# A change to a kernel

A Trainium2 kernel in raw Bass. Each change is traced through the code before it is run; then its result is given, and at the end why.

## The inputs

From the reference program:

~~~python
kernel_name = 'mk_adaln_d2_jaxref_r4_f5d11f'
~~~

The reference program's inputs, by name, type and shape:

~~~text
L0_attn_x: float32 [8, 512, 256]
L0_attn_norm_w: float32 [256]
L0_attn_Wq: float32 [256, 256]
L0_attn_Wk: float32 [256, 256]
L0_attn_Wv: float32 [256, 256]
L0_attn_Wqf: float32 [16, 16]
L0_attn_Wkf: float32 [16, 16]
L0_attn_Wout: float32 [512, 256]
L0_ffn_W_r: float32 [256, 256]
L0_ffn_W_k: float32 [256, 256]
L0_ffn_W_v: float32 [256, 256]
L0_ffn_mu_r: float32 [256]
L0_ffn_mu_k: float32 [256]
L0_c: float32 [8, 256]
L0_wmod: float32 [256, 1536]
L1_attn_w_qkv: float32 [256, 768]
L1_attn_w_proj: float32 [256, 256]
L1_attn_b_proj: float32 [256]
L1_ffn_w1_w: float32 [1024, 256]
L1_ffn_w1_s: float32 [1024]
L1_ffn_w2_w: float32 [1024, 256]
L1_ffn_w2_s: float32 [1024]
L1_ffn_h1_w: float32 [1024, 1024]
L1_ffn_h1_s: float32 [1024]
L1_ffn_h2_w: float32 [1024, 1024]
L1_ffn_h2_s: float32 [1024]
L1_ffn_w3_w: float32 [256, 1024]
L1_ffn_w3_s: float32 [256]
L1_c: float32 [8, 256]
L1_wmod: float32 [256, 1536]
~~~

## The kernel

This version passes the check below. Parts that the changes do not touch are left out, as marked.

~~~python
from contextlib import ExitStack
from dataclasses import dataclass
import numpy as np
import concourse.bass as bass
from concourse import mybir
F32 = mybir.dt.float32
F32R = mybir.dt.float32r
ALU = mybir.AluOpType
ACT = mybir.ActivationFunctionType
AX = mybir.AxisListType
P = 128
B = 8
S = 512
D = 256
NT = S // P
ND = D // P
NH = 16
HD = D // NH
# ... lines 19 to 22 left out
NHID = HID // P
NMOD = 6
# ... lines 25 to 32 left out
R = 32
class Fill:
    def __init__(self, slot, nth, full, free):
        self.slot, self.nth, self.full, self.free, self.before = slot, nth, full, free, []
def tally(order, *names):
    count = {}
    for step in order:
        if step[0] in names:
# ... lines 41 to 54 left out
ATT_WIDTH = (512, 512, 256)
# ... lines 56 to 59 left out
class Layer:
    sync: object
    gpsimd: object
    vector: object
    scalar: object
    tensor: object
    signals: dict
class Kept:
    def __init__(self, nc, ctx):
        def sb(name, shape, dt=F32):
            return ctx.enter_context(nc.sbuf_tensor("c_" + name, shape, dt))
# ... lines 71 to 78 left out
        self.modT = sb("modT", [P, (NMOD + 1) * ND, B])
        self.flag = sb("flag", [1, 2], mybir.dt.int32)
# ... lines 81 to 86 left out
        self.room = {slot: self.ps[:, banks[0]] if len(banks) == 1 else self.ps[:, banks[0]:banks[-1] + 1] for slot, banks in ROOMS.items()}
        self.filled = {slot: ctx.enter_context(nc.semaphore(f"{slot}_full")) for slot in ROOMS}
# ... lines 89 to 94 stand in the diff
PROBS = 4
XR = 3
# ... lines 97 to 105 stand in the diff
    if step[0] == "lin":
        return (2.6, 2.6, 1.7)[step[2]]
    if step[0] == "win":
        return (2.9, 1.5)[step[2]]
    return HOLD0.get(step[0], 0.0)
def needs_layer0(step):
# ... lines 112 to 114 left out
    if name == "stats":
        return [(("last", b - XR, 1), 9.0)]
# ... lines 117 to 123 stand in the diff
        return [(("norm", b), 6.0)]
    if name == "qk":
        return [(("hT", b, 1), 1.4), (("rms", b), 0.5), (("again", QUADS * b - 1), 0.5), (("tk", QUADS * b - 1), 0.5)]
# ... lines 127 to 140 left out
    if name == "lh":
        return [(("lv", n, 2), 1.5)]
    if name == "win":
        return [(("again", n), 1.4)]
    if name == "wv":
# ... lines 146 to 157 stand in the diff
    if name == "out":
        return [(("turn", b, i), 1.4) for i in range(4)] + [(("xg", b), 5.5)]
# ... lines 160 to 166 stand in the diff
        nth = 2 * b + step[2]
# ... lines 168 to 180 stand in the diff
def order_layer0():
    chains = [[] for _ in CHAINS0]
    def queue(i, *steps):
        for step in steps:
# ... lines 185 to 201 stand in the diff
    def slot_for(step):
        name = step[0]
        if name in ("wm", "lin", "win"):
# ... lines 205 to 210 left out
    def ready(step):
# ... lines 212 to 219 left out
        if slot and not (step[0] in ("lv", "wv") and step[2]):
            at = max(at, free[slot])
        if step[0] in ("lin", "win") and len(ring) >= PROBS:
# ... lines 223 to 241 left out
        if step[0] in ("lin", "win"):
# ... lines 243 to 246 left out
def first_layer(nc, ctx, room_ctx, kept, plan, fills, x_in_dram, norm_w, Wq, Wk, Wv, Wqf, Wkf, Wout, W_r, W_k, W_v, mu_r, mu_k, c, wmod, x_mid, next_weights, rope):
# ... lines 248 to 251 left out
    def sb(name, shape, dt=F32):
        return room_ctx.enter_context(nc.sbuf_tensor("a_" + name, shape, dt))
    def sem(name):
        return ctx.enter_context(nc.semaphore("a_" + name))
# ... lines 256 to 260 left out
    ident = identr[:].bitcast(F32)
    bandr = sb("bandr", [P, 512], F32R)
    wqk = sb("wqk", [P, ND, 2 * D])
    wv = sb("wv", [P, ND, D])
# ... lines 265 to 270 left out
    hg = sb("hg", [P, 2, D])
    h = sb("h", [P, NT, D])
    sq = sb("sq", [P, D])
    hT = sb("hT", [P, ND, S])
# ... lines 275 to 280 left out
    raw_next = [sb(f"raw_next{i}", [P, HID]) for i in range(2)]
    staged = [sb(f"staged{i}", [P, 512]) for i in range(2)]
# ... lines 283 to 288 stand in the diff
    wrT = sb("wrT", [P, ND, D])
    wkT = sb("wkT", [P, ND, D])
# ... lines 291 to 293 left out
    modT = sb("modT", [P, NMOD * ND, B])
    ga = sb("ga", [P, D])
    gb = sb("gb", [P, D])
    x = sb("x", [P, XR, NT, D])
    stats = sb("stats", [P, 2, NT, 6])
# ... lines 299 to 304 left out
    xT = sb("xT", [P, ND, S + 2])
# ... lines 306 to 328 left out
    s_setup = sem("dve_setup_step")
    s_ready = sem("weights_ready")
# ... lines 331 to 336 stand in the diff
    w_placed = [sem(f"staged{i}_placed") for i in range(2)]
    lows_zero = sem("low_bits_zeroed")
    low_ready = sem("low_bits_reduced")
    next_x = sem("next_x_loaded")
    x_in = [sem(f"x{i}_loaded") for i in range(XR)]
    dve_step = sem("dve_own_result")
# ... lines 343 to 349 stand in the diff
    sumsq_ready = sem("sumsq_ready")
# ... lines 351 to 358 left out
    pv_done = sem("value_products_done")
    x1_ready = sem("x_after_attention_ready")
# ... lines 361 to 364 left out
    rg_ready = sem("gated_r_ready")
    ka_ready = sem("squared_k_ready")
    x_done = sem("x_half_done")
    x_sent = sem("x_half_sent")
    x_v = x_in_dram.rearrange("b (t p) d -> b p t d", p=P)
    out_v = x_mid.rearrange("b (t p) d -> b p t d", p=P)
    rows = "(k p) n -> p k n"
# ... lines 372 to 375 left out
    def sync(sp):
        sp.dma_start(x[:, 0], x_v[0]).then_inc(x_in[0], 16)
        sp.dma_start(wm, wmod.rearrange(rows, p=P)).then_inc(s_wm, 16)
        for dst, src in ((wqk[:, :, 0:D], Wq.rearrange(rows, p=P)), (wqk[:, :, D:2 * D], Wk.rearrange(rows, p=P)),
                         (wv[:], Wv.rearrange(rows, p=P)), (raw[:, 0], W_r.rearrange(rows, p=P)), (raw[:, 1], W_k.rearrange(rows, p=P)),
                         (raw[:, 2], W_v.rearrange(rows, p=P)), (wout[:], Wout.rearrange(rows, p=P))):
            sp.dma_start(dst, src).then_inc(s_w, 16)
        sp.wait_ge(s_diag, 1)
        for i, w in enumerate((Wqf, Wkf)):
            for e in range(4):
                sp.dma_start(blocks[e * R:e * R + HD, i, e * R:e * R + HD], w).then_inc(s_blocks, 16)
        for b in range(1, XR):
            sp.dma_start(x[:, b], x_v[b]).then_inc(x_in[b], 16)
        for k in range(ND):
            sp.dma_start(cT_next[:, k, :], c_next[:, k * P:(k + 1) * P].rearrange("b p -> p b"), allow_slow_non_contiguous=True).then_inc(next_loaded, 16)
            sp.dma_start(wm_next[k], wmod_next[k * P:(k + 1) * P, :]).then_inc(next_loaded, 16)
        for dst, src in ((kept.s12[:, 0], w1_s), (kept.s12[:, 1], w2_s), (kept.s12[:, 2], h1_s), (kept.s12[:, 3], h2_s),
                         (kept.s3b[:, 0], w3_s), (kept.s3b[:, 1], b_proj)):
            sp.dma_start(dst, src.rearrange("(k p) -> p k", p=P), allow_slow_non_contiguous=True).then_inc(next_loaded, 16)
        def load(i):
            name, m, r = CHUNKS[i]
            w = weight[name]
            if r == 1:
                sp.dma_start(raw_next[i % 2][:], w[m * P:(m + 1) * P, :]).then_inc(raw_loaded[i % 2], 16)
# ... lines 400 to 405 stand in the diff
                         (kept.cossin[:, 0], rope[0].rearrange("(t p) d -> p t d", p=P)),
                         (kept.cossin[:, 1], rope[1].rearrange("(t p) d -> p t d", p=P))):
            sp.dma_start(dst, src).then_inc(rest_loaded, 16)
        def run(step):
            name, b = step[:2]
            if name == "wt":
# ... lines 412 to 414 left out
                sp.wait_ge(w_staged, nth + 1)
                if name == "w3":
                    to = kept.turned[name].rearrange("p (k n) -> p k n", n=D)[:, 4 * half:4 * half + 4, m * P:(m + 1) * P]
                else:
                    to = kept.turned[name][:, HID * m + 512 * half:HID * m + 512 * half + 512].rearrange("p (k n) -> p k n", n=P)
                sp.dma_start(to, staged[nth % 2][:].rearrange("p (k n) -> p k n", n=P)).then_inc(w_placed[nth % 2], 16)
# ... lines 421 to 426 stand in the diff
                sp.dma_start(out_v[b, :, 2 * half:2 * half + 2], x[:, b % XR, 2 * half:2 * half + 2]).then_inc(x_sent, 16)
                if half and b + XR < B:
                    sp.wait_ge(x_sent, 32 * (b + 1))
                    sp.dma_start(x[:, b % XR], x_v[b + XR]).then_inc(x_in[b % XR], 16)
                if half and b == 3:
                    for i in range(3):
                        sp.dma_start(kept.x[:, i], out_v[i]).then_inc(next_x, 16)
        return run
    def gpsimd(pool):
# ... lines 436 to 474 left out
        def run(step):
# ... lines 476 to 480 left out
            elif name == "qk" and b and step[2] == 0:
                u = fills["again", QUADS * b - 1]
                pool.wait_ge(filled[u.slot], u.full)
                nc.gpsimd.memset(nat[:, :, 0, :, HD:HD + 1], 0.0).then_inc(spare_zero, 1)
# ... lines 485 to 491 stand in the diff
                link(nc.gpsimd.tensor_tensor(h[:], h[:], ga[:].unsqueeze(1).broadcast_to([P, NT, D]), ALU.mult))
                nc.gpsimd.tensor_tensor(x[:, b % XR], x[:, b % XR], h[:], ALU.add).then_inc(xg_ready, 1)
            elif name == "lin":
# ... lines 495 to 518 left out
    def vector(dve):
# ... lines 520 to 555 left out
        def arrive(step):
            u = fills[step]
            dve.wait_ge(filled[u.slot], u.full)
            return room[u.slot], freed[u.slot]
# ... lines 560 to 568 left out
        def divide(step, lin):
            here, free = arrive(step)
            g = step[1] % QUADS
            turn = step[1] % 2
# ... lines 573 to 576 left out
            src = here.rearrange("p (t h v) -> p t h v", t=NT, v=R)
# ... lines 578 to 592 left out
        def run(step):
# ... lines 594 to 603 left out
            elif name == "flag":
# ... lines 605 to 608 left out
                nc.vector.tensor_scalar(kept.flag[:, 0:1], lowT[:, 0:1], 0.0, None, ALU.is_gt).then_inc(free, 1)
            elif name == "mod":
                here, free = arrive(step)
                dve.wait_ge(next_loaded, 16 * (2 * ND + 6))
                nc.vector.tensor_copy(kept.modT[:, 0:NMOD * ND].rearrange("p v b -> p (v b)"), here[:, 0:NMOD * ND * B]).then_inc(free, 1)
                u = fills[step]
                dve.wait_ge(freed[u.slot], u.free)
                modulation_setup(nc, dve, link, kept.modT, sgn, mag)
# ... lines 617 to 622 stand in the diff
                dve.wait_ge(x_in[b % XR], 16 * (b // XR + 1))
# ... lines 624 to 630 stand in the diff
                    ins = nc.vector.scalar_tensor_tensor(h[:, t], x[:, b % XR, t], meanvar[:, 0, t, 0:1], hg[:, 0], ALU.subtract, ALU.mult)
                link(ins)
                dve.wait_ge(rstd_ready[0], b + 1)
                for t in range(NT):
                    nc.vector.scalar_tensor_tensor(h[:, t], h[:, t], rstd[:, 0, t:t + 1], hg[:, 1], ALU.mult, ALU.add).then_inc(h_ready, 1)
# ... lines 636 to 638 left out
            elif name == "v":
# ... lines 640 to 642 left out
                if b >= 2 and i == 0:
                    z = QUADS * (b - 1) - 1
                    dve.wait_ge(pv_done, max(summed["lv", z, 2], summed["wv", z, 1]))
                dve.wait_ge(rstd_ready[1], b + 1)
                nc.vector.tensor_tensor(va[:, b % 2, tiles, :, 0:HD], here.rearrange("p (t h d) -> p t h d", t=2, d=HD),
                                        rstd[:, 1, tiles].unsqueeze(2).unsqueeze(3).broadcast_to([P, 2, NH, HD]), ALU.mult).then_inc(va_ready, 1)
                dve.wait_ge(va_ready, 2 * b + i + 1)
                dve.sem_inc(free, 1)
# ... lines 651 to 669 left out
            elif name == "out":
# ... lines 671 to 675 left out
                dve.wait_ge(x1_ready, 2 * b + i + 1)
                dve.sem_inc(free, 1)
# ... lines 678 to 684 left out
            elif name == "xT" and step[2]:
                dve.wait_ge(xT_ready, 2 * b + 2)
                for i in range(2):
# ... lines 688 to 690 left out
                    for k in range(ND):
                        nc.vector.scalar_tensor_tensor(mix[:, i, k], xT[:, k, 1:S + 1], mu[:, i, k:k + 1], mix[:, i, k], ALU.mult, ALU.add).then_inc(mix_ready, 1)
            elif name == "r":
                i = step[2]
# ... lines 695 to 701 stand in the diff
                link(nc.vector.tensor_scalar(ka[:, step[2]], here, 0.0, None, ALU.max))
                dve.sem_inc(free, 1)
                nc.vector.tensor_tensor(ka[:, step[2]], ka[:, step[2]], ka[:, step[2]], ALU.mult).then_inc(ka_ready, 1)
            elif name == "last":
                i = step[2]
                tiles = slice(2 * i, 2 * i + 2)
                dve.wait_ge(rg_ready, 2 * b + i + 1)
                free = gated(step, rg[:, tiles], x[:, b % XR, tiles], x_done)
                dve.wait_ge(x_done, 2 * b + i + 1)
                dve.sem_inc(free, 1)
        return run
    def scalar(act):
        for k in range(ND):
            act.dma_start(cT[:, k, :], c[:, k * P:(k + 1) * P].rearrange("b p -> p b"), allow_slow_non_contiguous=True).then_inc(s_c, 16)
        for dst, src in ((normw[:], norm_w), (mu[:, 0], mu_r), (mu[:, 1], mu_k)):
            act.dma_start(dst, src.rearrange("(k p) -> p k", p=P), allow_slow_non_contiguous=True).then_inc(s_small, 16)
# ... lines 718 to 720 left out
        def arrive(step):
            u = fills[step]
            act.wait_ge(filled[u.slot], u.full)
            return room[u.slot], freed[u.slot]
        def weights_room(step):
            nth = weighted[step]
            if nth > PROBS:
                old = ("lv" if step_of[nth - PROBS][0] == "lin" else "wv",) + step_of[nth - PROBS][1:]
                act.wait_ge(pv_done, summed[old])
            return probs[:, nth % PROBS]
        step_of = {nth: step for step, nth in weighted.items()}
        def run(step):
# ... lines 733 to 736 left out
            elif name == "wt":
                here, free = arrive(step)
                nth = 2 * b + step[2]
                if nth >= 2:
                    act.wait_ge(w_placed[nth % 2], 16 * (nth // 2))
                nc.scalar.copy(staged[nth % 2][:], here).then_inc(w_staged, 1)
                act.wait_ge(w_staged, nth + 1)
# ... lines 744 to 764 stand in the diff
                if b:
                    act.wait_ge(var_ready[1], b)
# ... lines 767 to 772 left out
                act.sem_inc(sumsq_ready, 1)
            elif name == "hT":
                here, free = arrive(step)
                k = step[2]
                nc.scalar.copy(hT[:, k], here).then_inc(hT_ready, 1)
                act.wait_ge(hT_ready, 2 * b + k + 1)
                act.sem_inc(free, 1)
# ... lines 780 to 817 left out
            elif name in ("lv", "wv") and step[2] == (2 if name == "lv" else 1):
                lin = name == "lv"
# ... lines 820 to 847 left out
    def tensor(pe):
# ... lines 849 to 871 left out
        def take(step):
            u = fills[step]
            for last in u.before:
                pe.wait_ge(freed[last.slot], last.free)
            return room[u.slot], filled[u.slot]
# ... lines 877 to 881 left out
        def gate_rows(step, which):
            here, full_sem = take(step)
            for i, v in enumerate(which):
                for k in range(ND):
                    ins = nc.tensor.transpose(here[:, i * D + k * P:i * D + (k + 1) * P],
                                              modT[:, v * ND + k, step[1]:step[1] + 1].broadcast_to([P, P]), ident)
            ins.then_inc(full_sem, 1)
# ... lines 889 to 908 left out
        def turn_quad(step):
# ... lines 910 to 918 left out
            for t in range(NT):
                src = natk(t) if name == "tk" else natq(t)
# ... lines 921 to 958 left out
        def values(step):
# ... lines 960 to 968 left out
            for at, (kb, o, *_) in enumerate(ATT_FILLS[j] if name == "lv" else WIN_FILLS[j]):
                if name == "lv":
                    q, pitch, first = S - kb * P, ATT_WIDTH[j], o
                elif j:
                    q, pitch, first = 192, 192, 0
                else:
                    q, pitch, first = ((192, 192, 0), (192, 192, 768), (P, P, 1536))[at]
# ... lines 976 to 980 left out
        def heads_back(step):
            here, full_sem = take(step)
            lin = step[0] == "lh"
# ... lines 984 to 1004 left out
        def feed(step):
# ... lines 1006 to 1017 left out
            src, w = (mix[:, 0], wrT) if name == "r" else (ka, wvT)
# ... lines 1019 to 1023 left out
        def turn_weights(step):
            here, full_sem = take(step)
# ... lines 1026 to 1033 left out
        def modulate_next(step):
            here, full_sem = take(step)
            pe.wait_ge(next_silu, 1)
            for j in range(NMOD * ND):
# ... lines 1038 to 1043 stand in the diff
            nc.tensor.transpose(here[0:1, 0:P], low[:, 0:1], ident).then_inc(full_sem, 1)
        def run(step):
            name = step[0]
            if name == "wt":
                turn_weights(step)
            elif name == "mod":
                modulate_next(step)
            elif name == "flag":
# ... lines 1052 to 1061 stand in the diff
                turn_norm(step, xn, xn_ready)
            elif name in ("qk", "v"):
# ... lines 1064 to 1078 left out
            elif name == "turn":
                turn_result(step)
            elif name == "out":
                project_out(step)
# ... lines 1083 to 1094 stand in the diff
        return [(("norm", b), 2.0)]
    if name == "proj":
        t = step[2]
        return [(("hT", b), 2.0)] + ([(("proj", b, t - 2), 2.6)] if t >= 2 else [])
# ... lines 1099 to 1120 left out
        half, i = step[2:]
        return [(("xT", b), 3.5)] if i == 0 and half == 0 else [(("up", b, half, i - 2), 3.0)]
    if name in ("h1", "h2"):
        half, i, j = step[2:]
# ... lines 1125 to 1132 left out
def weave(clock, done, chains):
    chains = [list(chain) for chain in chains if chain]
    out = []
    ahead = {x for chain in chains for x in chain}
    def ready(x):
        layer, step = x
# ... lines 1139 to 1155 left out
def maxima(b, g):
    return [("max", b, g, j) for j in range(len(MAX_FILLS))] + [("again", b, g)]
def order_layer1(tail):
# ... lines 1159 to 1161 left out
    def window(*chains, beside=()):
        nonlocal clock
        clock, steps = weave(clock, done, [there(chain) for chain in chains] + [list(beside)])
        o.extend(steps)
    def hidden(b, half):
        return [(name, b, half, i, j) for name in ("h1", "h2") for i in range(4) for j in range(2)]
# ... lines 1168 to 1172 left out
    window([("stats", 0), ("norm", 0)] + projected(0) + [x for g in range(QUADS) for x in maxima(0, g)],
           weighted(0, 0) + [("heads", 0, 1)] + weighted(0, 2), [("ga", 0), ("stats", 1)], beside=[(0, step) for step in tail])
    window([("norm", 1), ("heads", 0, 3), ("turn", 0, 0), ("turn", 0, 1), ("out", 0, 0), ("out", 0, 1), ("xT", 0)], projected(1) + maxima(1, 0) + maxima(1, 1))
# ... lines 1176 to 1182 stand in the diff
    o += [(1, ("last", B - 1, 1, t)) for t in range(2)]
    assert len(set(o)) == len(o)
# ... lines 1185 to 1202 left out
def both_orders():
    first, slots, _ = order_layer0()
    cut = max(i for i, step in enumerate(first) if step[0] in ("lv", "lh", "wv", "wh", "wt", "flag")) + 1
    return [(0, step) for step in first[:cut]] + order_layer1(first[cut:]), slots
def fills_of(plan, slots):
    fills, users = ({}, {}), [[] for _ in range(8)]
    nth, full, free = ({slot: 0 for slot in ROOMS} for _ in range(3))
    for layer, step in plan:
# ... lines 1211 to 1217 stand in the diff
        free[slot] += 2 if name == "proj" else 1
        fill = fills[layer][step] = Fill(slot, nth[slot], full[slot], free[slot])
# ... lines 1220 to 1225 left out
def second_layer(nc, ctx, room_ctx, kept, plan, both_fills, first, x_mid, out):
    fills = both_fills[1]
    def sb(name, shape, dt=F32):
        return room_ctx.enter_context(nc.sbuf_tensor("b_" + name, shape, dt))
    def sem(name):
        return ctx.enter_context(nc.semaphore("b_" + name))
# ... lines 1232 to 1234 left out
    s12, modT, flag, x = kept.s12, kept.modT, kept.flag, kept.x
    ident = identr[:].bitcast(F32)
    causal = causalr[:].bitcast(F32)
    gates = kept.va[:, 1].rearrange("p t h d -> p (t h d)")
    ga = gates[:, 0:2 * D].rearrange("p (v d) -> p v d", v=2)
    gb = gates[:, 2 * D:3 * D]
    stats = sb("stats", [P, 2, NT, 6])
# ... lines 1242 to 1262 left out
    hT = work[:, 1024:2048].rearrange("p (k s) -> p k s", k=ND)
# ... lines 1264 to 1270 left out
    hn_ready = sem("first_norm_tile_ready")
# ... lines 1272 to 1279 left out
    pv_done = sem("value_products_done")
    ga_ready = sem("attention_gates_ready")
    gb_ready = sem("feed_gate_ready")
    xg_ready = sem("x_plus_bias_ready")
    x1_ready = sem("x_after_attention_ready")
# ... lines 1285 to 1291 left out
    x_done = sem("x_half_done")
    x_sent = sem("x_half_sent")
# ... lines 1294 to 1296 left out
    def attention_over(engine):
        engine.wait_ge(first["pv_done"], (len(ATT_FILLS) + len(WIN_FILLS)) * QUADS * B)
# ... lines 1299 to 1305 left out
    def sync(sp):
        def load_weights(*which):
            for name in which:
                w = {"w1": w1T, "w2": w2T, "h1": h1T, "h2": h2T, "w3": w3T}[name]
                form = "p k n -> p (k n)" if name == "w3" else "p m k n -> p (m k n)"
                sp.dma_start(w[:].bitcast(F32).rearrange(form), kept.turned[name]).then_inc(weights_in[name], 16)
        for i in range(2):
# ... lines 1313 to 1329 stand in the diff
                if half and b == B - 1:
                    sp.wait_ge(x_sent, 32 * B)
        return run
    def gpsimd(pool):
# ... lines 1334 to 1338 left out
        def run(step):
# ... lines 1340 to 1343 left out
                    pool.wait_ge(filled[u.slot], u.full)
                    nc.gpsimd.memset(nat[:, :, 0, :, HD:HD + 1], 0.0).then_inc(spare_zero, 1)
# ... lines 1346 to 1352 stand in the diff
                g, j = step[2:]
                nth = (b * QUADS + g) * 3 + j
# ... lines 1355 to 1369 left out
    def vector(dve):
# ... lines 1371 to 1378 left out
        def arrive(step):
            u = fills[step]
            dve.wait_ge(filled[u.slot], u.full)
            return freed[u.slot]
# ... lines 1383 to 1393 left out
        def rotate(b, t):
# ... lines 1395 to 1397 left out
            src = room[slot_of(("proj", b, t))][:, 0].rearrange("p (h d) -> p h d", d=HD)
# ... lines 1399 to 1427 left out
        def split_input(b, half):
            if half == 0:
                dve.wait_ge(hfull_ready, b + 1)
            for k in range(ND):
                src = hfull[:, k, half * HALF:(half + 1) * HALF]
                link(nc.vector.tensor_copy(h2r[:, k, 0], src))
                nc.vector.tensor_tensor(h2r[:, k, 1], src, h2r[:, k, 0].bitcast(F32), ALU.subtract).then_inc(h2_ready, 1)
        def run(step):
# ... lines 1436 to 1449 left out
            elif name == "heads":
                free = arrive(step)
                src = room["misc"].rearrange("p (t h v) -> p t h v", t=NT, v=R)
# ... lines 1453 to 1470 left out
            elif name == "up":
# ... lines 1472 to 1481 left out
                dve.sem_inc(free, 1)
                nc.vector.tensor_copy(act_a[:, i, 0], z).then_inc(a_high, 1)
            elif name in ("h1", "h2") and step[4]:
                half, i = step[2:4]
                nth = ((b * 2 + half) * 2 + (name == "h2")) * 4 + i
                dst = (act_a if name == "h2" else act_b)[:, 2 * i:2 * i + 2]
                dve.wait_ge(gelu_ready, nth + 1)
                z = full[nth % 2].rearrange("p (m s) -> p m s", m=2)
                link(nc.vector.tensor_copy(dst[:, :, 0], z))
                nc.vector.tensor_tensor(dst[:, :, 1], z, dst[:, :, 0].bitcast(F32), ALU.subtract).then_inc(h_split, 1)
# ... lines 1492 to 1498 stand in the diff
        return run
    def scalar(act):
        attention_over(act)
        def arrive(step):
            u = fills[step]
            act.wait_ge(filled[u.slot], u.full)
            return room[u.slot], freed[u.slot]
        def run(step):
            name, b = step[:2]
            if name == "hT":
# ... lines 1509 to 1513 left out
                act.sem_inc(free, 1)
# ... lines 1515 to 1520 left out
            elif name in ("tq", "tk"):
                here, free = arrive(step)
                t = step[2]
                dst = qT if name == "tq" else kT
# ... lines 1525 to 1528 left out
            elif name == "att":
# ... lines 1530 to 1533 left out
                if nth >= 2:
                    act.wait_ge(pv_done, nth - 1)
# ... lines 1536 to 1541 left out
                act.sem_inc(free, 1)
            elif name == "values" and step[3] == 2:
                u = fills["values", b, step[2], 0]
                act.wait_ge(pv_done, 3 * (b * QUADS + step[2] + 1))
                if b + step[2]:
                    v = fills["heads", b, step[2] - 1] if step[2] else fills["heads", b - 1, QUADS - 1]
                    act.wait_ge(filled[v.slot], v.full)
                nc.scalar.copy(sums, room["acc"]).then_inc(freed[u.slot], 1)
# ... lines 1550 to 1569 stand in the diff
                    ins = nc.scalar.activation(hfull[:, k], here[:, k], ACT.Identity, bias=modT[:, 3 * ND + k, b:b + 1], scale=modT[:, 4 * ND + k, b:b + 1])
                ins.then_inc(hfull_ready, 1)
                act.wait_ge(hfull_ready, b + 1)
                act.sem_inc(free, 1)
# ... lines 1574 to 1580 left out
            elif name in ("h1", "h2") and step[4]:
# ... lines 1582 to 1584 left out
                if name == "h1" and i == 0:
                    act.wait_ge(pv_done, min(3 * QUADS * (b + 1) + 6 * (half + 1), 3 * QUADS * B))
# ... lines 1587 to 1595 left out
    def tensor(pe, before):
# ... lines 1597 to 1600 left out
        def take(step):
            u = fills[step]
            for last in u.before:
                pe.wait_ge(freed[last.slot], last.free)
            return room[u.slot], filled[u.slot]
# ... lines 1606 to 1608 left out
        def program(exact):
# ... lines 1610 to 1627 left out
            def turn_nat(step):
# ... lines 1629 to 1632 left out
                src = natq(t) if name == "tq" else natk(t)
# ... lines 1634 to 1667 left out
            def values(step):
# ... lines 1669 to 1689 left out
            def turn_result(step):
                b, i = step[1:]
                here, full_sem = take(step)
# ... lines 1693 to 1697 left out
            def project_out(step):
                b, i = step[1:]
                here, full_sem = take(step)
                u = fills["turn", b, 1]
                pe.wait_ge(freed[u.slot], u.free)
                for t in range(2):
                    for k in range(ND):
# ... lines 1705 to 1717 stand in the diff
                        pe.wait_ge(first[0], first[1] + k // first[2] + 1)
                    for i in range(2):
                        ins = nc.tensor.matmul(dst, view(w[:, m, k]), view(src[:, k, i]),
                                               start=(k == 0 and i == 0), stop=(k == nk - 1 and i == 1))
                return ins
            def gate_up(step):
                b, half, i = step[1:]
                here, full_sem = take(step)
                first = (h2_ready, (b * 2 + half) * ND, 1) if i == 0 else None
# ... lines 1727 to 1731 left out
            def hidden(step):
                name, b, half, i, j = step
                here, full_sem = take(step) if j == 0 else landing(step[:4] + (0,))
                if b + half + i + j == 0:
                    pe.wait_ge(weights_in[name], 16)
                if name == "h1":
                    first = (a_ready, (b * 2 + half) * NHID, 1) if i + j == 0 else None
                    ins = product(here[:, j * HALF:(j + 1) * HALF], h1T, 2 * i + j, act_a, NHID, first)
                else:
                    first = (h_split, (b * 2 + half) * 8, 2) if i + j == 0 else None
                    ins = product(here[:, j * HALF:(j + 1) * HALF], h2T, 2 * i + j, act_b, NHID, first)
                if j:
                    ins.then_inc(full_sem, 1)
# ... lines 1745 to 1757 left out
            for layer, step in rest:
# ... lines 1759 to 1777 left out
                elif name == "heads":
                    heads_back(step)
                elif name == "turn":
# ... lines 1781 to 1788 stand in the diff
                    hidden(step)
                elif name == "last":
# ... lines 1791 to 1799 left out
def layer1(nc, x_mid, w_qkv, w_proj, b_proj, w1_w, w1_s, w2_w, w2_s, h1_w, h1_s, h2_w, h2_s, w3_w, w3_s, c, wmod, rope, out):
# ... lines 1801 to 1803 left out
    turn = next(i for i, (layer, step) in enumerate(plan) if layer)
    with ExitStack() as ctx:
        kept = Kept(nc, ctx)
# ... lines 1807 to 1857 left out
~~~

## The check

Each version is built for the chip and then run in the instruction-level simulator with its race detector on. The run must end, and the outputs must be finite and agree with the reference within bounds. A version can fail by a data race, a semaphore race, a deadlock, NaN or inf, wrong values, a read of memory that it has not written, or a refusal by the build. The simulator fills memory that was never written with NaN and refuses most reads of bytes that still belong to an earlier tile. The race detector takes semaphore waits and drains, with what follows from them, as order. Queue order serves between TensorE's matmuls and transposes, except in the row-tile case below; on another engine it does not order a compute instruction's write after an earlier compute instruction's read, whatever the distance. It also counts as data races, when nothing orders them, two engines on one PSUM bank and 32-partition quadrant, reads included; two matmuls from different row tiles of one tiling mode into one bank and quadrant; and two Pool instructions in which different Q7 cores both read or both write the same 16 partitions, the cores being counted from each operand's start partition. A wait on an engine's compute instruction covers its earlier compute instructions. Most reads of SBUF or PSUM bytes last written under another tensor's name are refused, padding included.

## Change 1, to the kernel above

~~~diff
--- before.py
+++ after.py
@@ -89,6 +89,10 @@
         self.freed = {slot: ctx.enter_context(nc.semaphore(f"{slot}_free")) for slot in ROOMS}
         self.turned = {name: nc.dram_tensor("turned_" + name, (P, n), F32, kind="Internal").ap()
                        for name, n in (("w1", ND * HID), ("w2", ND * HID), ("h1", NHID * HID), ("h2", NHID * HID), ("w3", NHID * D))}
+        self.gate_rows = [nc.dram_tensor(f"gate_rows{i}", (n * ND * B, P), F32, kind="Internal").ap() for i, n in enumerate((NMOD, NMOD + 1))]
+    def gate_row(self, layer, v, b):
+        rows = self.gate_rows[layer].rearrange("(v k b) d -> v b k d", k=ND, b=B)[v, b]
+        return rows.unsqueeze(0).broadcast_to([P, ND, P])
 ROOMS = {"wide": (0, 1, 2, 3), "acc0": (4,), "acc1": (5,), "m0": (6,), "m1": (7,), "low": (0, 1), "high": (2, 3), "acc": (4,), "misc": (5,), "f0": (6,), "f1": (7,)}
 ROOM0 = {"wide": (0, 1, 2, 3), "acc0": (4,), "acc1": (5,), "m0": (6,), "m1": (7,)}
 RING = 4
@@ -97,9 +101,9 @@
 WIN_MAX = (((0, 0, 0, 128), (1, 128, 64, 192), (2, 320, 192, 192)), ((3, 0, 320, 192),))
 WIN_FILLS = (((0, 0, 192), (1, 192, 192), (3, 384, 128)), ((2, 0, 192),))
 COST0 = {"hg": 0.45, "ga": 0.25, "gb": 0.25, "hT": 0.45, "qk": 1.75, "v": 1.75, "tq": 0.45, "tk": 0.45, "fold": 0.9, "wm": 1.6, "again": 0.45,
-         "lin": 1.2, "lv": 1.1, "lh": 0.45, "win": 0.95, "wv": 0.9, "wh": 0.45, "turn": 0.45, "out": 3.5, "xT": 0.45, "wt": 0.45, "mod": 5.0, "flag": 0.2, "r": 1.75, "kk": 1.75, "last": 1.75}
+         "lin": 1.2, "lv": 1.1, "lh": 0.45, "win": 0.95, "wv": 0.9, "wh": 0.45, "turn": 0.45, "out": 3.5, "xT": 0.45, "wt": 0.45, "mod": 5.0, "rows": 0.2, "flag": 0.2, "r": 1.75, "kk": 1.75, "last": 1.75}
 HOLD0 = {"hg": 1.2, "ga": 0.9, "gb": 0.9, "hT": 1.2, "qk": 1.4, "v": 1.5, "tq": 1.3, "tk": 1.3, "fold": 1.4, "again": 1.3, "lh": 2.0, "wh": 1.7,
-         "turn": 1.3, "wt": 1.5, "mod": 1.0, "flag": 1.0, "out": 2.4, "xT": 1.4, "r": 1.3, "kk": 1.4, "last": 2.4}
+         "turn": 1.3, "wt": 1.5, "mod": 1.0, "rows": 1.0, "flag": 1.0, "out": 2.4, "xT": 1.4, "r": 1.3, "kk": 1.4, "last": 2.4}
 def hold_layer0(step):
     if step[0] == "wm":
         return (3.4, 1.7)[step[2]]
@@ -117,7 +121,7 @@
     if name == "hg":
         return [(("norm", b - 1), 0.0)]
     if name == "norm":
-        return [(("stats", b), 3.5), (("hg", b), 1.2), (("xg", b - 1), 5.5)]
+        return [(("stats", b), 3.5), (("xg", b - 1), 5.5)] + ([(("hg", 0), 1.2)] if b == 0 else [])
     if name == "hT":
         return [(("norm", b), 4.0)] + [(("v", b - 1, 1), 0.0)]
     if name == "rms":
@@ -146,12 +150,8 @@
         return [(("win", n, step[2]), (6.8, 3.4)[step[2]]), (("v", q, 1), 1.6)]
     if name == "wh":
         return [(("wv", n, 1), 1.5)]
-    if name == "ga":
-        return [(("out", b - 1, 1), 2.5)]
     if name == "xg":
-        return [(("ga", b), 1.0), (("hT", b, 1), 0.0), (("norm", b), 5.5)]
-    if name == "gb":
-        return [(("r", b - 1, 1), 3.5)]
+        return [(("out", b - 1, 1), 6.0), (("hT", b, 1), 0.0), (("norm", b), 5.5), (("rows", 0, 0), 6.0)]
     if name == "turn":
         i = step[2]
         return [((("lh", "wh")[i // 2], QUADS * b + 2 * (i % 2) + 1), 1.8), (("last", b - 1, 1), 2.0)]
@@ -160,7 +160,7 @@
     if name == "xT":
         return [(("out", b, 1), 6.8)]
     if name == "r":
-        return [(("xT", b, 1), 4.2), (("gb", b), 1.0)]
+        return [(("xT", b, 1), 4.2)]
     if name == "kk":
         return [(("xT", b, 1), 6.4)]
     if name == "wt":
@@ -168,13 +168,15 @@
         return ([(("wt", b - 2, 1), 7.0)] if b >= 2 else []) + ([(("wt", (nth - 2) // 2, nth % 2), 4.5)] if nth >= 2 else [])
     if name == "mod":
         return [(("v", 0, 1), 4.0)]
+    if name == "rows":
+        return [(("mod", 0), 12.0)] if step[2] else [(("hT", 0, 1), 0.0)]
     if name == "flag":
         return [(("wt", len(CHUNKS) - 1, 1), 3.5)]
     if name == "last":
         return [(("kk", b, 1), 1.5), (("r", b, 1), 2.5)]
     return []
 CHAINS0 = (("stats", "hg", "norm", "hT", "rms", "qk", "v"), ("tq", "tk", "fold", "wm", "again"), ("lin",), ("lv", "lh"), ("win",), ("wv", "wh"),
-           ("ga", "xg", "gb"), ("turn", "out", "xT", "r", "kk", "last"), ("mod", "wt", "flag"))
+           ("xg",), ("turn", "out", "xT", "r", "kk", "last"), ("mod", "rows", "wt", "flag"))
 AHEAD0 = {"stats": -8.8, "hg": -2.35, "norm": 4.0, "hT": 5.5, "rms": -14.65, "qk": -2.05, "v": -5.55, "tq": -7.25, "tk": -7.35, "fold": -0.15,
           "wm": 0.45, "again": -11.95, "lin": 1.2, "lv": 0.75, "lh": -0.55, "win": -15.7, "wv": 0.7, "wh": 1.75, "ga": -6.35, "xg": 9.85, "gb": 2.35,
           "turn": 5.2, "out": 2.9, "xT": 0.25, "r": 3.85, "kk": 12.55, "last": -8.7}
@@ -185,17 +187,19 @@
             first = QUADS * step[1] if step[0] in CHAINS0[0] + CHAINS0[6] + CHAINS0[7] else step[1]
             chains[i].append((first + AHEAD0[step[0]] + (0.2 * step[2] if len(step) > 2 else 0.0), step))
     for b in range(B):
-        queue(0, ("stats", b), ("hg", b), ("norm", b), ("hT", b, 0), ("hT", b, 1), ("rms", b), *(("qk", b, t) for t in range(NT)), ("v", b, 0), ("v", b, 1))
+        queue(0, ("stats", b), *([("hg", 0)] if b == 0 else []), ("norm", b), ("hT", b, 0), ("hT", b, 1), ("rms", b), *(("qk", b, t) for t in range(NT)), ("v", b, 0), ("v", b, 1))
         for n in range(QUADS * b, QUADS * b + QUADS):
             queue(1, ("tq", n), ("tk", n), ("fold", n), ("wm", n, 0), ("wm", n, 1), ("again", n))
             queue(2, ("lin", n, 0), ("lin", n, 1), ("lin", n, 2))
             queue(3, ("lv", n, 0), ("lv", n, 1), ("lv", n, 2), ("lh", n))
             queue(4, ("win", n, 0), ("win", n, 1))
             queue(5, ("wv", n, 0), ("wv", n, 1), ("wh", n))
-        queue(6, ("ga", b), ("xg", b), ("gb", b))
+        queue(6, ("xg", b))
         queue(7, *(("turn", b, i) for i in (0, 2, 1, 3)), ("out", b, 0), ("out", b, 1), ("xT", b, 0), ("xT", b, 1), ("r", b, 0), ("r", b, 1),
               ("kk", b, 0), ("kk", b, 1), ("last", b, 0), ("last", b, 1))
     chains[8] = [(2.0, ("mod", 0))] + [(2.2 + 0.6 * (2 * i + j), ("wt", i, j)) for i in range(len(CHUNKS)) for j in range(2)] + [(30.0, ("flag", 0))]
+    chains[8].insert(5, (chains[8][4][0], ("rows", 0, 1)))
+    chains[8].insert(0, (-20.0, ("rows", 0, 0)))
     clock, done, order, slots = 0.0, {}, [], {}
     free = {slot: 0.0 for slot in ROOM0}
     ring = []
@@ -283,6 +287,7 @@
     lows = sb("lows", [P, HID])
     low = sb("low", [P, 2])
     lowT = sb("lowT", [1, P])
+    gate_cols = sb("gate_cols", [(NMOD + 1) * ND * B, P])
     cT_next = sb("cT_next", [P, ND, B])
     cS_next = sb("cS_next", [P, ND, B])
     wout = sb("wout", [P, 2 * ND, D])
@@ -331,6 +336,9 @@
     next_loaded = sem("next_modulation_loaded")
     rest_loaded = sem("next_projections_loaded")
     next_silu = sem("next_silu_ready")
+    next_mod_ready = sem("next_modulation_ready")
+    rows_ready = sem("gate_rows_ready")
+    rows_placed = sem("gate_rows_placed")
     raw_loaded = [sem(f"raw_weights{i}_loaded") for i in range(2)]
     w_staged = sem("weights_staged")
     w_checked = sem("low_bits_collected")
@@ -343,7 +351,8 @@
     pool_step = sem("pool_own_result")
     var_ready = [sem(f"var{i}_ready") for i in range(3)]
     rstd_ready = [sem(f"rstd{i}_ready") for i in range(3)]
-    hg_ready = sem("norm_gates_ready")
+    hg_first = sem("first_norm_gates_ready")
+    hg_ready = sem("norm_gates_loaded")
     ga_ready = sem("attention_gate_ready")
     gb_ready = sem("feed_gate_ready")
     h_ready = sem("h_ready")
@@ -400,6 +409,8 @@
             else:
                 sp.dma_start(raw_next[i % 2][:].rearrange("p (m n) -> p m n", m=r),
                              w[m * r * P:(m + 1) * r * P, :].rearrange("(m p) n -> p m n", p=P)).then_inc(raw_loaded[i % 2], 16)
+        def load_gate(dst, v, b, ready):
+            sp.dma_start(dst.rearrange("p (k d) -> p k d", d=P), kept.gate_row(0, v, b)).then_inc(ready, 16)
         load(0)
         load(1)
         for dst, src in ((kept.wqkv[:], w_qkv.rearrange(rows, p=P)), (kept.wproj[:], w_proj.rearrange(rows, p=P)),
@@ -421,6 +432,25 @@
                 if half and i + 2 < len(CHUNKS):
                     sp.wait_ge(w_checked, i + 1)
                     load(i + 2)
+            elif name == "rows":
+                i = step[2]
+                sp.wait_ge(rows_ready, i + 1)
+                sp.dma_start(kept.gate_rows[i], gate_cols[0:(NMOD + i) * ND * B, :]).then_inc(rows_placed, 16)
+                if i == 0:
+                    sp.wait_ge(rows_placed, 16)
+                    load_gate(ga[:], 2, 0, ga_ready)
+                    load_gate(gb[:], 5, 0, gb_ready)
+            elif name == "rms" and b + 1 < B:
+                sp.wait_ge(rows_placed, 16)
+                sp.wait_ge(h_ready, NT * (b + 1))
+                load_gate(hg[:, 0], 1, b + 1, hg_ready)
+                load_gate(hg[:, 1], 0, b + 1, hg_ready)
+            elif name == "xT" and step[2] and b + 1 < B:
+                sp.wait_ge(x1_ready, 2 * (b + 1))
+                load_gate(ga[:], 2, b + 1, ga_ready)
+            elif name == "kk" and step[2] and b + 1 < B:
+                sp.wait_ge(rg_ready, 2 * (b + 1))
+                load_gate(gb[:], 5, b + 1, gb_ready)
             elif name == "last":
                 half = step[2]
                 sp.wait_ge(x_done, 2 * b + half + 1)
@@ -485,7 +515,7 @@
             elif name == "out" and step[2]:
                 power(2, b)
             elif name == "xg":
-                pool.wait_ge(ga_ready, b + 1)
+                pool.wait_ge(ga_ready, 16 * (b + 1))
                 pool.wait_ge(sumsq_ready, b + 1)
                 u = fills["hT", b, 1]
                 pool.wait_ge(filled[u.slot], u.full)
@@ -617,6 +647,7 @@
                 for k in range(ND):
                     link(nc.vector.tensor_scalar(kept.modT[:, NMOD * ND + k], kept.modT[:, 2 * ND + k], kept.s3b[:, 1, k:k + 1], None, ALU.mult))
                     link(nc.vector.tensor_scalar(kept.modT[:, 5 * ND + k], kept.modT[:, 5 * ND + k], kept.s3b[:, 0, k:k + 1], None, ALU.mult))
+                dve.sem_inc(next_mod_ready, 1)
                 link(nc.vector.tensor_scalar(kept.s12[:, 0], kept.s12[:, 0], 0.5, None, ALU.mult))
                 link(nc.vector.tensor_tensor(kept.s12[:, 1], kept.s12[:, 1], kept.s12[:, 0], ALU.mult))
             elif name == "stats":
@@ -624,7 +655,10 @@
                 statistics(0, x[:, b % XR], range(NT))
                 send_variance(0, 0)
             elif name == "norm":
-                dve.wait_ge(hg_ready, b + 1)
+                if b:
+                    dve.wait_ge(hg_ready, 32 * b)
+                else:
+                    dve.wait_ge(hg_first, 1)
                 if b:
                     dve.wait_ge(xg_ready, b)
                 for t in range(NT):
@@ -695,7 +729,7 @@
                 tiles = slice(2 * i, 2 * i + 2)
                 dve.wait_ge(tanh_ready, 2 * b + i + 1)
                 if i == 0:
-                    dve.wait_ge(gb_ready, b + 1)
+                    dve.wait_ge(gb_ready, 16 * (b + 1))
                 nc.vector.scalar_tensor_tensor(rg[:, tiles], rg[:, tiles], 1.0, gb[:].unsqueeze(1).broadcast_to([P, 2, D]), ALU.add, ALU.mult).then_inc(rg_ready, 1)
             elif name == "kk":
                 here, free = arrive(step)
@@ -744,21 +778,17 @@
                 act.sem_inc(free, 1)
             elif name == "hg":
                 here, free = arrive(step)
-                if b:
-                    act.wait_ge(h_ready, NT * b)
-                nc.scalar.copy(hg[:].rearrange("p v d -> p (v d)"), here).then_inc(hg_ready, 1)
-                act.wait_ge(hg_ready, b + 1)
+                nc.scalar.copy(hg[:].rearrange("p v d -> p (v d)"), here).then_inc(hg_first, 1)
+                act.wait_ge(hg_first, 1)
                 act.sem_inc(free, 1)
-            elif name in ("ga", "gb"):
-                here, free = arrive(step)
-                dst, ready = (ga, ga_ready) if name == "ga" else (gb, gb_ready)
-                if b:
-                    if name == "ga":
-                        act.wait_ge(x1_ready, 2 * b)
-                    else:
-                        act.wait_ge(rg_ready, 2 * b)
-                nc.scalar.copy(dst[:], here[:, 0:D]).then_inc(ready, 1)
-                act.wait_ge(ready, b + 1)
+            elif name == "rows":
+                here, free = arrive(step)
+                i = step[2]
+                n = (NMOD + i) * ND * B
+                if i:
+                    act.wait_ge(rows_placed, 16)
+                nc.scalar.copy(gate_cols[0:n], here[0:n, 0:P]).then_inc(rows_ready, 1)
+                act.wait_ge(rows_ready, i + 1)
                 act.sem_inc(free, 1)
             elif name == "norm":
                 act.wait_ge(h_ready, NT * (b + 1))
@@ -1038,6 +1068,13 @@
                 for k in range(ND):
                     ins = nc.tensor.matmul(here[:, j * B:(j + 1) * B], wm_next[k][:, j * P:(j + 1) * P], cS_next[:, k], start=(k == 0), stop=(k == ND - 1))
             ins.then_inc(full_sem, 1)
+        def turn_gates(step):
+            here, full_sem = take(step)
+            i = step[2]
+            if i:
+                pe.wait_ge(next_mod_ready, 1)
+            src = kept.modT if i else modT
+            nc.tensor.transpose(here[0:(NMOD + i) * ND * B, 0:P], src[:].rearrange("p v b -> p (v b)"), ident).then_inc(full_sem, 1)
         def turn_low(step):
             here, full_sem = take(step)
             pe.wait_ge(low_ready, 1)
@@ -1052,10 +1089,8 @@
                 turn_low(step)
             elif name == "hg":
                 gate_rows(step, (1, 0))
-            elif name == "ga":
-                gate_rows(step, (2,))
-            elif name == "gb":
-                gate_rows(step, (5,))
+            elif name == "rows":
+                turn_gates(step)
             elif name == "hT":
                 turn_norm(step, h, h_ready)
             elif name == "xT":
@@ -1083,12 +1118,12 @@
             elif name in ("r", "kk", "last"):
                 feed(step)
         return run
-    return Layer(sync, gpsimd, vector, scalar, tensor, {"pv_done": pv_done, "x_sent": x_sent, "x_done": x_done, "w_placed": w_placed,
+    return Layer(sync, gpsimd, vector, scalar, tensor, {"pv_done": pv_done, "x_sent": x_sent, "x_done": x_done, "w_placed": w_placed, "rows_placed": rows_placed,
                                                         "next_x": next_x, "rest_loaded": rest_loaded})
 HALF = S // 2
 MAX_FILLS = (((3, 0),), ((2, 0), (0, 384)), ((1, 0),))
 COST = {"hT": 0.9, "proj": 2.6, "tq": 0.45, "tk": 0.45, "max": 1.6, "again": 0.45, "att": 1.2, "values": 1.1, "heads": 0.45, "turn": 0.45,
-        "out": 1.75, "xT": 0.9, "ga": 0.45, "gb": 0.25, "split": 0.0, "stats": 0.0, "norm": 0.0, "up": 0.96, "h1": 1.9, "h2": 1.9, "last": 1.9}
+        "out": 1.75, "xT": 0.9, "ga": 0.0, "split": 0.0, "stats": 0.0, "norm": 0.0, "up": 0.96, "h1": 1.9, "h2": 1.9, "last": 1.9}
 def needs(step):
     name, b = step[:2]
     if name in ("hT", "ga"):
@@ -1176,7 +1211,7 @@
     for b in range(B):
         n, m = b + 1, b + 2
         window(weighted(n, 0), [("split", b, 0)] + [("last", b - 1, 1, t) for t in range(2)] + gated_units(b, 0))
-        window([("heads", n, 1)] + maxima(n, 2) + [("ga", n), ("gb", b)] + maxima(n, 3), hidden(b, 0))
+        window([("heads", n, 1)] + maxima(n, 2) + [("ga", n)] + maxima(n, 3), hidden(b, 0))
         window([("stats", m)] + weighted(n, 2), [("split", b, 1)] + [("last", b, 0, t) for t in range(2)] + gated_units(b, 1))
         window([("norm", m), ("heads", n, 3), ("turn", n, 0), ("turn", n, 1), ("out", n, 0), ("out", n, 1), ("xT", n)],
                projected(m) + maxima(m, 0) + maxima(m, 1), hidden(b, 1))
@@ -1211,7 +1246,7 @@
         name = step[0]
         if layer == 0 and (step not in slots or name in ("lv", "wv") and step[2]):
             continue
-        if layer == 1 and (name in ("split", "stats", "norm") or name in ("values", "last") and step[3] or name in ("h1", "h2") and step[4]):
+        if layer == 1 and (name in ("split", "stats", "norm", "ga") or name in ("values", "last") and step[3] or name in ("h1", "h2") and step[4]):
             continue
         slot = slot_of(step) if layer else slots[step]
         full[slot] += name not in ("values", "lv", "wv")
@@ -1313,17 +1348,31 @@
             sp.wait_ge(first["w_placed"][i], 16 * len(CHUNKS))
         attention_over(sp)
         load_weights("w1", "w2", "h1")
+        def load_attention_gates(b):
+            for i, v in enumerate((2, 6)):
+                sp.dma_start(ga[:, i].rearrange("p (k d) -> p k d", d=P), kept.gate_row(1, v, b)).then_inc(ga_ready, 16)
+        def load_feed_gate(b):
+            sp.dma_start(gb.rearrange("p (k d) -> p k d", d=P), kept.gate_row(1, 5, b)).then_inc(gb_ready, 16)
+        sp.wait_ge(first["rows_placed"], 32)
+        load_attention_gates(0)
+        load_feed_gate(0)
         def load_x(b):
             sp.dma_start(x[:, b % 3], x_v[b]).then_inc(x_in[b % 3], 16)
         def run(step):
             name, b = step[:2]
-            if name == "split" and b + step[2] == 0:
-                sp.wait_ge(first["x_sent"], 32 * B)
-                load_weights("h2", "w3")
+            if name == "split" and step[2] == 0:
+                if b == 0:
+                    sp.wait_ge(first["x_sent"], 32 * B)
+                    load_weights("h2", "w3")
+                if b + 1 < B:
+                    sp.wait_ge(x1_ready, 2 * (b + 1))
+                    load_attention_gates(b + 1)
             elif name == "last" and step[3]:
                 half = step[2]
                 sp.wait_ge(x_done, 2 * b + half + 1)
                 sp.dma_start(out_v[b, :, 2 * half:2 * half + 2], x[:, b % 3, 2 * half:2 * half + 2]).then_inc(x_sent, 16)
+                if half and b + 1 < B:
+                    load_feed_gate(b + 1)
                 if half and b + 3 < B:
                     sp.wait_ge(x_sent, 32 * (b + 1))
                     load_x(b + 3)
@@ -1346,7 +1395,8 @@
             elif name == "stats":
                 power(0, b)
             elif name == "ga":
-                pool.wait_ge(ga_ready, b + 1)
+                pool.wait_ge(hn_ready, NT * (b + 1))
+                pool.wait_ge(ga_ready, 32 * (b + 1))
                 xb = x[:, b % 3]
                 nc.gpsimd.tensor_tensor(xb, xb, ga[:, 1:2, :].broadcast_to([P, NT, D]), ALU.add).then_inc(xg_ready, 1)
             elif name == "att":
@@ -1492,7 +1542,7 @@
             elif name == "last" and step[3]:
                 half = step[2]
                 if half == 0:
-                    dve.wait_ge(gb_ready, b + 1)
+                    dve.wait_ge(gb_ready, 16 * (b + 1))
                 free = gated(("last", b, half, 0), gb.unsqueeze(1), x[:, b % 3, 2 * half:2 * half + 2], x_done)
                 dve.wait_ge(x_done, 2 * b + half + 1)
                 dve.sem_inc(free, 1)
@@ -1550,20 +1600,6 @@
             elif name == "turn":
                 here, free = arrive(step)
                 nc.scalar.copy(oT[:, step[2]], here).then_inc(free, 1)
-            elif name == "ga":
-                here, free = arrive(step)
-                if b:
-                    act.wait_ge(x1_ready, 2 * b)
-                nc.scalar.copy(ga.rearrange("p v d -> p (v d)"), here).then_inc(ga_ready, 1)
-                act.wait_ge(ga_ready, b + 1)
-                act.sem_inc(free, 1)
-            elif name == "gb":
-                here, free = arrive(step)
-                if b:
-                    act.wait_ge(x_done, 2 * b)
-                nc.scalar.copy(gb, here[:, 0:D]).then_inc(gb_ready, 1)
-                act.wait_ge(gb_ready, b + 1)
-                act.sem_inc(free, 1)
             elif name == "xT":
                 here, free = arrive(step)
                 for k in range(ND):
@@ -1705,13 +1741,6 @@
                         ins = nc.tensor.matmul(here[:, t * D:(t + 1) * D], oT[:, k, (2 * i + t) * P:(2 * i + t + 1) * P], wproj[:, k],
                                                start=(k == 0), stop=(k == ND - 1))
                 ins.then_inc(full_sem, 1)
-            def gate_rows(step):
-                here, full_sem = take(step)
-                for i, v in enumerate((2, 6) if step[0] == "ga" else (5,)):
-                    for k in range(ND):
-                        ins = nc.tensor.transpose(here[:, i * D + k * P:i * D + (k + 1) * P],
-                                                  modT[:, v * ND + k, step[1]:step[1] + 1].broadcast_to([P, P]), ident)
-                ins.then_inc(full_sem, 1)
             def product(dst, w, m, src, nk, first):
                 for k in range(nk):
                     if first is not None and k % first[2] == 0:
@@ -1781,8 +1810,6 @@
                     turn_result(step)
                 elif name == "out":
                     project_out(step)
-                elif name in ("ga", "gb"):
-                    gate_rows(step)
                 elif name == "up":
                     gate_up(step)
                 elif name in ("h1", "h2"):
~~~

### Trace

1. Hunks in order.
- `Kept`: internal DRAM `gate_rows0` (96 x 128) and `gate_rows1` (112 x 128); `gate_row` yields a [128, 2, 128] broadcast.
- Costs, needs and chains, layer 0: `hg` only for b = 0, `ga`/`gb` steps gone, `rows` 0 and 1 in chain 8.
- `gate_cols`: SBUF [112, 128].
- Semaphores `next_mod_ready`, `rows_ready`, `rows_placed`, `hg_first`.
- SP: `load_gate`, plus branches `rows`, `rms`, `xT`, `kk`.
- Pool `xg`: wait becomes 16(b+1). DVE: `next_mod_ready`, `hg_ready` at 32b, `gb_ready` at 16(b+1).
- ACT: `hg` for b = 0, `rows` copy; `ga`/`gb` removed. PE: `turn_gates`.
- Layer 1: `ga`/`gb` fills removed; SP loads `ga`, `gb` inside `kept.va[:, 1]`; Pool and DVE waits change; ACT and PE blocks removed.

2. Is the data layout right? `modT` is [P, (v k), B], so its flat column is (v*2+k)*8+b. The transpose sends [128, 96] to `here[0:96, 0:128]`, row (v k b), column p. `gate_row` uses `"(v k b) d -> v b k d"` and takes `[v, b]`, giving [k, d]: element k*128+d, the same order as the old `gate_rows`. Row (5, 1, 7) is 11*8+7 = 95, the last of 96. Layer 1 reads v = 6, whose last row is 13*8+7 = 111 of 112. Correct.

3. Are operands legal? The transpose has a [128, 96] or [128, 112] fp32 input and a PSUM output from partition 0 in 512 bytes of a bank. ACT copies PSUM to SBUF. DMA touches only SBUF and DRAM. The broadcast is on the source; the destination names each element once, as the Trainium skill's DMA page requires. A cast on SP would be refused by that page's rule that casts need GpSimd: `gb` and `ga` are views of `kept.va`, read by Pool and DVE with no `.bitcast(F32)`, whereas F32R tensors such as `act_a` are bitcast on such reads. `sb` defaults to F32. The declaration is left out, but nothing printed makes these views F32R.

4. Does `rows` 0 read finished `modT`? It stands after `hT` 0,1, which PE starts after `h_ready` from DVE; the modulation setup precedes that in DVE's work. `rows` 1 waits `next_mod_ready`, a `dve.sem_inc` after waits that cover every write of `kept.modT`. Step 3's `gate_cols[0:n]` is written for exactly the rows that the DMA reads.

5. `gate_cols` reuse: ACT's second copy waits `rows_placed` 16, the first DMA's whole count; the second DMA waits `rows_ready` 2. So the second DMA cannot be in flight during the first, and a wait for 16 can only be met by the first. The skill warns that two DMAs in flight on one semaphore mix counts; here they are serial. Closed.

6. Can SP block itself at `rms` 0? It waits `rows_placed` 16, posted by SP's own `rows` 0. `rows` 0 must therefore be earlier in the plan. `rms` needs `("norm", b), 6.0` and follows `hT` 0,1 in its chain; `rows` 0 needs only `hT` 0,1 with 0.0, and `hT` starts from norm + 4.0 at 0.45 each. With each `hT` holding its room for 1.2 more, that makes `rows` 0 available near norm + 5.65, below 6.0, and its key is -20.0 against -14.65. The selection lines are left out, but time and key both put `rows` first.

7. `hg`: norm 0 waits `hg_first` 1. At `rms` 0 SP waits `h_ready` 4, after all reads of `hg`, then adds 32; norm 1 waits 32. At `rms` 3 it waits 16, the total becomes 128, and norm 4 waits 128. At `rms` 6 the total is 224 = 32*7, for norm 7. Both loads are counted together and the next pair starts after the norm that waited. No mixing.

8. `ga`, layer 0: `rows` 0 gives 16, xg 0 waits 16. At xT 0,1 SP waits `x1_ready` 2, and the next load makes 32 for xg 1; the last makes 128 for xg 7. The old ACT overwrite relied on the same `x1_ready`, and x1 follows the Pool update of the same x. `gb`: load b+1 waits `rg_ready` 2(b+1), after both halves read it; r 7 waits 128. Both reuses are ordered.

9. Can xg b precede xT b-1,1 in the plan, so that Pool waits on a later SP step? Needs are `out` + 6.0 against `out` + 6.8, so it is conceivable; the keys say 4b+9.85 against about 4b-3.55, which favours xT. If xg were first, SP's wait is only `x1_ready` from `out` b-1, already earlier. A cycle would need an SP wait between them, such as a `wt`, that depends on Pool past xg. No printed line shows that.

10. Other SP waits: kk waits on r and rms on norm, both earlier in the plan, and r b+1 follows kk b in its own chain. `rows` 1 stands before the third chunk's `wt`, hence before the cut.

11. Layer 1: SP waits `attention_over`, then `rows_placed` 32, then loads both gates, so the DRAM read is after its write and `kept.va` is free of attention reads. `ga` counts 32 per b; load b+1 at split b,0 waits `x1_ready` 2(b+1). ga 1 stands in the window after split 0,0. `gb` load b+1 follows `x_done` 2b+2; b = 7 has 128. The removed `ga` fill is skipped in `fills_of`, `gb` leaves the plan, and their PE and ACT entries leave together.

12. Pool's x update lost its old path through PE and ACT. The new `hn_ready` at NT(b+1) orders it after norm's reads of x on DVE, and norm b is earlier in the plan through `("norm", b)`. Closed.

13. Does a layer 1 tensor overwrite `gate_cols` before the second `rows` DMA has finished reading? `load_weights("w1", "w2", "h1")` stands before `sp.wait_ge(first["rows_placed"], 32)`. If one of these lies on `gate_cols`, that wait is too late for the write, and `attention_over` as printed names only `pv_done`. The addresses depend on allocations left out. The DMA itself belongs to an early step (after the second chunk), and SP's repeated `rows_placed` waits ask only 16. This remains the one open exposure; no printed line establishes an overlap.

14. Forecast: values, counts, operands and reuse all close. The riskiest new access is the loading of layer 1 gates from DRAM, closed by `sp.wait_ge(first["rows_placed"], 32)`. A data race at the room hand-over (step 13) is possible first, then a plan-order deadlock (step 9); neither is shown. The version is expected to pass, with moderate confidence.

Verdict before the run: it passes the check (chance of passing: 64 in 100).

### Result

The version passed the check.

## Why change 1 passed

A near version failed with a data race:

~~~text
RaceCondition: Single-core race (core 0)
WRITE(c_x) without proper synchronization with prior op READ(c_x) which is DVE instruction #791, but this WRITE is only synchronized with DVE instructions through #790.
[cut]
~~~

From that version to this one:

~~~diff
--- before.py
+++ after.py
@@ -1396,4 +1396,5 @@
                 power(0, b)
             elif name == "ga":
+                pool.wait_ge(hn_ready, NT * (b + 1))
                 pool.wait_ge(ga_ready, 32 * (b + 1))
                 xb = x[:, b % 3]
~~~

The place most easily broken is Pool's in-place update of `x` at layer 1's `ga`: `nc.gpsimd.tensor_tensor(xb, xb, ga[:, 1:2, :]...)`, which overwrites `x[:, b % 3]` that norm on DVE has just read. Before the change, `ga_ready` came from an ACT copy of a PE fill. The plan put that fill after norm, so PE's wait for norm's tiles likely carried the order to Pool; the `hT` lines are left out. Now `ga_ready` counts SP DMAs that for batch 0 follow only SP's waits on layer 0's work, `rows_placed` the last of them, and for later batches `x1_ready` of the previous batch. For batch 0 it therefore says nothing about norm. For later batches the printed windows put `("norm", b)` before `("out", b - 1, ...)`, so `x1_ready` probably covers norm there; the lines that post it are left out.

The deciding line is `pool.wait_ge(hn_ready, NT * (b + 1))`. The near version differs only in lacking it, and failed with a WRITE of `c_x` against a READ by DVE #791, the write being synchronised with DVE only through #790. `c_x` is `kept.x`. The message does not name the writer; it is likely this Pool add, and #791 likely a norm read.

The rule is in the message and the check: a write on another engine needs a wait that covers the earlier read. The Trainium skill agrees that engines are ordered only through semaphores. The near version on a chip: not run.

The trace in hindsight. The forecast was right. Step 12 decided it: it saw that Pool's x update lost its path through PE and ACT and that `hn_ready` at NT(b+1) restores the order, exactly the line the near version lacks. Step 14 ranked another access as riskiest, the gate loads behind `rows_placed` 32.

Recounted: 112 rows, last rows 95 and 111, 224 for seven `hg` pairs, 128 for eight single gate loads.

Steps 3, 4, 6, 9 and 13 rested on left-out lines: the F32 type of `kept.va`, the `modT` setup, the selection loop, the value of `QUADS` and SBUF addresses. The pass settles, for the simulator, the doubts of step 9 (plan order) and step 13 (room hand-over).

To carry over. When a producer moves from PE and ACT to a DMA, list what else its ready semaphore ordered. Here a Pool write in place still needed a wait that covers the DVE reads that the old path had covered.
